# A change to a kernel

A Trainium2 kernel in raw Bass. Each change is traced through the code before it is run; then its result is given, and at the end why.

## The inputs

From the reference program:

~~~python
kernel_name = 'mk_gnn_resnorm_d4_gnn_r32_586bf6'
~~~

The reference program's inputs, by name, type and shape:

~~~text
x: float32 [3125, 128]
src: int32 [53125]
dst: int32 [53125]
edge_attr_128: float32 [53125, 128]
L0_gnn_eps1: float32 []
L0_gnn_w1a: float32 [128, 128]
L0_gnn_b1a: float32 [128]
L0_gnn_g1: float32 [128]
L0_gnn_bt1: float32 [128]
L0_gnn_w1b: float32 [128, 128]
L0_gnn_b1b: float32 [128]
L0_gnn_eps2: float32 []
L0_gnn_w2a: float32 [128, 128]
L0_gnn_b2a: float32 [128]
L0_gnn_g2: float32 [128]
L0_gnn_bt2: float32 [128]
L0_gnn_w2b: float32 [128, 128]
L0_gnn_b2b: float32 [128]
L1_gnn_msg_W1: float32 [384, 128]
L1_gnn_msg_b1: float32 [128]
L1_gnn_msg_W2: float32 [128, 128]
L1_gnn_msg_b2: float32 [128]
L1_gnn_upd_W1: float32 [256, 128]
L1_gnn_upd_b1: float32 [128]
L1_gnn_upd_W2: float32 [128, 128]
L1_gnn_upd_b2: float32 [128]
L1_gnn_ln_gamma: float32 [128]
L1_gnn_ln_beta: float32 [128]
L2_gnn_W1: float32 [3, 256, 256]
L2_gnn_b1: float32 [3, 256]
L2_gnn_gamma: float32 [3, 256]
L2_gnn_beta: float32 [3, 256]
L2_gnn_W2: float32 [3, 128, 256]
L2_gnn_b2: float32 [3, 128]
L3_gnn_W1: float32 [128, 128]
L3_gnn_b1: float32 [128]
L3_gnn_W2: float32 [128, 128]
L3_gnn_b2: float32 [128]
~~~

## The kernel

This version passes the check below. Parts that the changes do not touch are left out, as marked.

~~~python
from contextlib import ExitStack
import numpy as np
import concourse.bass as bass
from concourse import mybir
F32 = mybir.dt.float32
I32 = mybir.dt.int32
BF16 = mybir.dt.bfloat16
FP16 = mybir.dt.float16
FP8 = mybir.dt.float8e4
I8 = mybir.dt.int8
ALU = mybir.AluOpType
ACT = mybir.ActivationFunctionType
AX = mybir.AxisListType
D = 128
N_NODES = 3125
N_TILES = -(-N_NODES // D)
NP = N_TILES * D
# ... lines 18 to 21 left out
EP = NG * GE
WIN = 64
N_WIN = NP // WIN
# ... lines 25 to 28 left out
ADJ_WIN = 20
# ... lines 30 to 33 left out
SPILLS = 5
# ... lines 35 to 38 left out
N_LAYERS2 = 3
WIDE_FROM = WIN
HALVES = (slice(0, N_TILES // 2), slice(N_TILES // 2, N_TILES))
FIRST_ENDS = (512, 1024, 1536, 2048, 2432, 2752, NP)
NODES_PER_GROUP = N_NODES * GE / N_EDGES
FIRST_FROM = [-(-b // NODES_PER_GROUP) + 2 for b in FIRST_ENDS[:-1]] + [NG]
FIRST_FROM = [int(g) for g in FIRST_FROM]
FIRST_SPANS = list(zip((0,) + FIRST_ENDS[:-1], FIRST_ENDS))
N_FIRST = len(FIRST_ENDS)
def first_steps():
    last = N_FIRST - 1
    beside = [[] for _ in range(NG)]
    for b in range(last):
        steps = [(b, p, t) for p in (0, 1, 2, None) for t in range(N_TILES)]
        begin, end = FIRST_FROM[b] + 1, min(FIRST_FROM[b + 1] + 1, NG)
        for n, step in enumerate(steps):
# ... lines 55 to 69 left out
ONE_BY_ONE = ["consts", "loaded_sp", "loaded_gam", "loaded_act", "setup_to_pe", "setup_to_dve", "lane_set", "loaded_idx", "windows_set",
              "irregular_set", "act_done", "dve_done", "cleared",
              "e_relu", "idx_lo", "idx_hi", "idx_all", "oh_off", "oh_sq", "msg", "tabd_cast", "tabd_rest", "oh", "oh_x", "mm_x", "add_x", "pre_x", "adj_zero", "key_oh", "lane_sq", "lane_oh",
              "lane_mm", "deg_sum", "deg_mm", "deg_out", "adj_spill",
# ... lines 74 to 80 stand in the diff
         "pre_in": UNROLL, "pre_out": UNROLL, "adj_back": SPILLS}
class Turn:
    def __init__(self, bank, mm, free, out):
        self.bank, self.mm, self.free, self.out = bank, mm, free, out
# ... lines 85 to 91 left out
    def add(self, **counts):
        for name, k in counts.items():
            self.n[name] = self[name] + k
# ... lines 95 to 97 left out
    def turns(self, emptied_by):
        out = []
        for e in emptied_by:
            k = self.turn % 4
            self.turn += 1
            name = {"a": "turn_act", "d": "turn_dve"}[e]
            self.add(turn_mm=1, **{name: 1})
            out.append(Turn(k, self["turn_mm"], self.emptied[k], (name, self[name])))
            self.emptied[k] = out[-1].out
        return out
# ... lines 108 to 110 left out
        self.add(oh=NG, sc_mm=NG, sc_add=NG, oh_x=NG * (N_WIN - 1), mm_x=NG * (N_WIN - 1), add_x=NG * (N_WIN - 1))
    def windows(self):
        self.add(win_out=NG + 1, win_t=NG + 1, sc_add=LAG)
# ... lines 114 to 116 left out
        self.sem, self.n = sem, 0
    def did(self, ins):
        ins.then_inc(self.sem, 1)
        self.n += 1
        return self.n
def build(nc, x_n, x_t, e_t, src_g, idx_g, dst_p, dst_row, src_p, weights, cols, rows, eps, gammas, out):
    with ExitStack() as ctx:
        def sb(name, shape, dt=F32):
            return ctx.enter_context(nc.sbuf_tensor(name, shape, dt))
# ... lines 126 to 131 left out
        ident = sb("ident", [D, D])
        ident_h = sb("ident_h", [D, D], BF16)
        ones = sb("ones", [D, D])
        ones_h = sb("ones_h", [D, 1], FP16)
        eps_c = sb("eps_c", [D, 1])
        node_no = sb("node_no", [D, D])
        win_off = sb("win_off", [D, N_WIN])
        node_col_i = sb("node_col_i", [D, 1], I32)
        dst_rel = sb("dst_rel", [D, NG * GC])
        w0_i = sb("w0_i", [1, LAG + NG], I32)
# ... lines 142 to 147 stand in the diff
        deg, gam_row = deg_all[0:1, :], deg_all[:, 0:N_LAYERS2 * 2 * D]
        tA = sb("tA", [D, NP])
        tN = sb("tN", [D, N_TILES, 2 * D])
        part2 = sb("part2", [D, N_TILES, D], BF16)
        vec = sb("vec", [D, 4 * N_TILES])
# ... lines 153 to 166 left out
        def ring(shape, dt=F32, parts=D):
            at, n = used[0], int(np.prod(shape))
# ... lines 169 to 177 left out
        xT = ring([NP])
# ... lines 179 to 192 left out
        psum = ctx.enter_context(nc.psum_tensor("psum", [D, 8, 512], F32))
        banks, acc_ps, st_ps, x_ps = psum[:, 0:4, :], psum[:, 4:6, :], psum[:, 6, :], psum[:, 7, :]
# ... lines 195 to 224 left out
        S = {name: ctx.enter_context(nc.semaphore(name)) for name in names}
        def W(name):
            at, width = WEIGHTS[name]
            return w_all[:, at:at + width]
        def col(name):
            i = COLS.index(name)
            return col_all[:, i:i + 1]
        def row(name):
            i = ROWS.index(name)
            return row_all[:, i * D:(i + 1) * D]
        def blocks():
            return [(a, min(a + 512, NP)) for a in range(0, NP, 512)]
        def quads():
            return [(t0, min(4, N_TILES - t0)) for t0 in range(0, N_TILES, 4)]
# ... lines 239 to 241 left out
        N_BLOCKS = len(blocks())
        ALTERNATE = "adadada"
# ... lines 244 to 248 left out
        a0, a1 = acc[:, 0, :], acc[:, 1, :]
# ... lines 250 to 252 left out
        y3 = tN[:, :, 0:D]
# ... lines 254 to 257 left out
        sums1 = [(a0, D)]
        sums2 = [(a0, D), (a1, D)]
        node_sums = chan[:, 22:22 + N_BLOCKS]
        msg_col = chan[:, 30:31]
        chan_of = [chan[:, 2 * k:2 * k + 2] for k in range(10)]
# ... lines 263 to 270 stand in the diff
        def edge_ps(j):
            return banks[:, 2 * (j % 2):2 * (j % 2) + 2, :].rearrange("p b f -> p (b f)")
# ... lines 273 to 275 left out
        def count_again(T, first=False):
# ... lines 277 to 280 left out
            T.add(part_cast=6, part_rest=4, again_done=1, again_ready=1, sc_mm=NG, sc_add=NG, oh=NG, cleared=1, oh_x=NG * (N_WIN - 1), mm_x=NG * (N_WIN - 1),
                  add_x=NG * (N_WIN - 1), table_again=16)
            T.ring("slot_in", 16 * TRIPS)
            T.ring("rows_again", 16 * GC * TRIPS)
# ... lines 285 to 290 stand in the diff
            T.ring("slot_in", 64 * UNROLL // E_SLOTS * TRIPS)
            T.ring("rows_in", 16 * GC * TRIPS)
# ... lines 293 to 307 left out
        def idx_at(j, k):
            at = j % (UNROLL // 2) * GC
# ... lines 310 to 329 left out
        def sp_load_e(sp, T, g, j, of=None):
# ... lines 331 to 334 left out
        def e_value(T, i, j, loads=1):
# ... lines 336 to 352 left out
        def dve_wide(dve, T, wide, g, sums):
            with dve.If(wide > 0):
                with dve.Fori(1, N_WIN) as k:
                    at = g * (N_WIN - 1) + k
# ... lines 357 to 382 left out
        def pe_window(pe, T, g, j, halves):
            pe.wait_ge(S["oh"], T["oh"] + g + 1)
            pe.wait_ge(S["win_out"], T["win_out"] + g)
            for c in range(GC):
                at = (c % 2) * WIN
# ... lines 388 to 402 left out
        def dve_window(dve, T, a, w0, slot, halves):
            dve.wait_ge(S["win_t"], T["win_t"] + a - (LAG - 2))
            dve.wait_ge(S["sc_add"], T["sc_add"] + a)
            to = acc[:, 0:halves, bass.ds(w0, WIN)]
            dve.tensor_tensor(to, to, window_ps(slot)[:, 0:halves * WIN].rearrange("p (h n) -> p h n", h=halves), ALU.add
                              ).then_inc(S["sc_add"], 1)
        def dense_out(eng, T):
            for b, (lo, hi) in enumerate(blocks()):
                if b % 2 == 0 and eng is nc.scalar:
                    eng.wait_ge(S["block_mm"], T["block_mm"] + b + 1)
                    eng.activation(a0[:, lo:hi], psum[:, b, 0:hi - lo], ACT.Identity, scale=BYTES_PER_ONE).then_inc(S["block_a"], 1)
                if b % 2 == 1 and eng is nc.vector:
                    eng.wait_ge(S["block_mm"], T["block_mm"] + b + 1)
                    eng.tensor_scalar(a0[:, lo:hi], psum[:, b, 0:hi - lo], BYTES_PER_ONE, None, ALU.mult).then_inc(S["block_d"], 1)
        BLOCK_HALVES = (slice(0, 512 * (N_BLOCKS // 2)), slice(512 * (N_BLOCKS // 2), NP))
        def pe_product(pe, turns, terms, halves_of=None):
            for n_, (k, (a, b)) in enumerate(zip(turns, blocks())):
                if k.free:
                    pe.wait_ge(S[k.free[0]], k.free[1])
                if halves_of and n_ in (0, N_BLOCKS // 2):
                    pe.wait_ge(S[halves_of[0]], halves_of[1] + (2 if n_ else 1))
                for n, (lhs, rhs) in enumerate(terms):
                    mm = pe.matmul(banks[:, k.bank, 0:b - a], lhs, rhs[:, a:b], start=(n == 0), stop=(n == len(terms) - 1))
                mm.then_inc(S["turn_mm"], 1)
        def act_product(act, turns, to, func, bias, sums=None):
            for n, (k, (a, b)) in enumerate(zip(turns, blocks())):
                act.wait_ge(S["turn_mm"], k.mm)
                if sums is None:
                    act.activation(to[:, a:b], banks[:, k.bank, 0:b - a], func, bias=bias).then_inc(S["turn_act"], 1)
                else:
                    end = min(b, N_NODES)
                    if end < b:
# ... lines 435 to 446 stand in the diff
        def act_empty(act, turns, to, spans):
            for k, (t0, n) in zip(turns, spans):
                if k.out[0] == "turn_act":
                    act.wait_ge(S["turn_mm"], k.mm)
                    act.copy(*to(k.bank, t0, n)).then_inc(S["turn_act"], 1)
        def dve_empty(dve, turns, to, spans):
            for k, (t0, n) in zip(turns, spans):
                if k.out[0] == "turn_dve":
                    dve.wait_ge(S["turn_mm"], k.mm)
# ... lines 456 to 461 stand in the diff
            def pair(bank, t0, n):
                return tN[:, t0:t0 + n, at:at + width], banks[:, bank, 0:n * width].rearrange("p (t f) -> p t f", f=width)
            return pair
        def wait_turns(eng, turns):
            for name in ("turn_act", "turn_dve"):
# ... lines 467 to 476 stand in the diff
                mm.then_inc(S["turn_mm"], 1)
        def sp_table(sp, turns, table, width, at=0):
            stored = 0
            for n_, (t0, n) in enumerate(table_quads(width)):
                if t0 + n - stored >= 8 or t0 + n == N_TILES:
                    wait_turns(sp, turns[max(0, n_ - 1):n_ + 1])
                    sp.dma_start(table[stored * D:(t0 + n) * D, :].rearrange("(t p) f -> p t f", p=D),
                                 tN[:, stored:t0 + n, at:at + width]).then_inc(S["table_w"], 16)
                    stored = t0 + n
        def pe_program(pe):
# ... lines 487 to 501 left out
            def first_step(b, p, t):
# ... lines 503 to 510 left out
                else:
                    if t == 0:
                        pe.wait_ge(S["part_cast"], 2 * p + 2)
# ... lines 514 to 519 left out
            for g in range(NG):
# ... lines 521 to 530 left out
                for n, (b, p, t) in enumerate(BESIDE[g]):
                    if n == 0 or (p, t) == (0, 0):
                        pe.wait_ge(S["adj_add"], T["adj_add"] + 2 * FIRST_FROM[b])
                    first_step(b, p, t)
# ... lines 535 to 550 stand in the diff
                pe.wait_ge(S["cleared"], T["cleared"] + 1)
                if with_degrees:
                    pe.matmul(st_ps[:, 0:N_TILES], v_row[:, :], ones[0:1, 0:N_TILES], start=True, stop=False,
# ... lines 554 to 572 left out
            pe.matmul(x_ps[:, 0:1], ones[:, :], small[:, 14:15], start=True, stop=True).then_inc(S["bad_mm"], 1)
# ... lines 574 to 601 left out
                count_again(T)
            def gin(wa, wb, fold=False):
# ... lines 604 to 613 stand in the diff
            def turn_tA():
                product = T["turn_act"]
                pe_turn_tiles(pe, T.turns(ALTERNATE), lambda t: tA[:, t * D:(t + 1) * D], product)
            def turn_xN():
                pe.wait_ge(S["xn_ready"], T["xn_ready"] + 1)
                T.add(xn_ready=1)
                pe_turn_tiles(pe, T.turns(ALTERNATE), lambda t: xN[:, t, :])
            pe.wait_ge(S["again_done"], T["again_done"])
            pe.wait_ge(S["loaded_act"], 16 * 8)
            gin("w1a", "w1b")
            turn_tA()
            again(degrees=True)
            gin("w2a", "w2b", True)
            turn_tA()
            turn_xN()
            pe.wait_ge(S["xt_ready"], 1)
# ... lines 630 to 663 left out
            pe_turn_window(pe, T, NG, (NG + 1) % 2, 1)
            count_block1(T)
# ... lines 666 to 675 stand in the diff
                pe.wait_ge(S["pre"], T["pre"] + g - 1)
                for c in range(GC):
                    mm = pe.matmul(banks[:, 2 * (j % 2) + c // 2, (c % 2) * 256:(c % 2) * 256 + 256],
                                   e_ring[:, j % E_SLOTS, c * D:(c + 1) * D], W(f"ee{l}"), start=True, stop=True)
                mm.then_inc(S["ve_mm"], 1)
# ... lines 681 to 688 stand in the diff
                    mm = pe.matmul(st_ps[0:1, 0:2 * D], outdeg[:, t:t + 1], tN[:, t, :], start=(t == 0), stop=False)
                mm.then_inc(S["st_mm"], 1)
# ... lines 691 to 697 left out
                pe.matmul(st_ps[0:1, 0:2 * D], e_total[:, :], W(f"ee{l}"), start=False, stop=True).then_inc(S["st_mm"], 1)
# ... lines 699 to 707 left out
                pe.matmul(x_ps[:, 0:2 * D], ones[:, :], low_diag, start=True, stop=True).then_inc(S["spread_mm"], 1)
                pe.wait_ge(S["shift_ready"], T["shift_ready"] + 1)
                pe.matmul(x_ps[0:1, 2 * D:3 * D], SH[:, 0:1], W(f"eo_lo{l}"), start=True, stop=False)
                pe.matmul(x_ps[0:1, 2 * D:3 * D], SH[:, 1:2], W(f"eo_hi{l}"), start=False, stop=True).then_inc(S["vrow_mm"], 1)
# ... lines 712 to 721 left out
                pe_turn_window(pe, T, NG, (NG + 1) % 2, 2)
                count_sum2(T)
# ... lines 724 to 733 stand in the diff
                pe_product(pe, T.turns("a" * N_BLOCKS), [(W(w), a0)])
                turn_tA()
        def dve_program(dve):
            T = Tally()
            v = Steps(S["dve_done"])
            dve.wait_ge(S["consts"], 8)
            v.did(dve.tensor_copy(node_no[:, :], scratch[:, 512:640].bitcast(I32)))
# ... lines 741 to 746 stand in the diff
            dve.wait_ge(S["loaded_idx"], 16 * 2)
            dve.wait_ge(v.sem, v.did(dve.tensor_copy(dst_rel[:, :], dst_i)))
            big, neg = scratch[:, 0:NG * GC], scratch[:, 2560:2560 + NG * GC]
            dve.wait_ge(v.sem, v.did(dve.tensor_scalar(neg, dst_rel[:, :], 0.0, 4.0 * NP, ALU.is_lt, ALU.mult)))
# ... lines 751 to 759 left out
            dve.wait_ge(v.sem, v.did(dve.tensor_reduce(ends[:, 0:2], x_ps[0:NG, 0:2 * D].rearrange("p (k f) -> p k f", k=2), AX.X, ALU.min)))
            dve.wait_ge(v.sem, v.did(dve.tensor_reduce(ends[:, 2:4], x_ps[0:NG, 2 * D:4 * D].rearrange("p (k f) -> p k f", k=2), AX.X, ALU.max)))
            v.did(dve.tensor_tensor(small[0:NG, 1:2], ends[:, 0:1], ends[:, 1:2], ALU.min))
            v.did(dve.tensor_tensor(small[0:NG, 2:3], ends[:, 2:3], ends[:, 3:4], ALU.max))
            dve.wait_ge(v.sem, v.did(dve.tensor_tensor(small[0:NG, 24:26], ends[:, 2:4], ends[:, 0:2], ALU.subtract)))
            dve.wait_ge(v.sem, v.did(dve.tensor_tensor(small[0:NG, 3:4], small[0:NG, 2:3], small[0:NG, 1:2], ALU.subtract)))
            v.did(dve.tensor_scalar(small[0:NG, 24:26], small[0:NG, 24:26], float(ADJ_WIN), None, ALU.is_ge))
            dve.wait_ge(v.sem, v.did(dve.tensor_scalar(small[0:NG, 4:5], small[0:NG, 3:4], float(WIDE_FROM), None, ALU.is_ge)))
            line, early = small[0:NG, 27:28], small[0:NG, 30:31]
            dve.wait_ge(v.sem, v.did(dve.tensor_scalar(line, line, NODES_PER_GROUP, -2 * NODES_PER_GROUP, ALU.mult, ALU.add)))
            dve.wait_ge(v.sem, v.did(dve.tensor_scalar(early, small[0:NG, 1:2], line, 0.5, ALU.subtract, ALU.is_lt)))
# ... lines 771 to 814 left out
            def add_counts(g, j):
                for k in range(2):
                    start = dve.value_load(adj_at_i[0:1, bass.ds(2 * g + k, 1)], min_val=0, max_val=N_NODES - 1)
                    to = counts[:, :, bass.ds(start, ADJ_WIN)]
# ... lines 819 to 861 left out
            dve.wait_ge(v.sem, v.did(dve.tensor_scalar(gam_row, gam_row, 0.0, 2.0, ALU.is_ge, ALU.mult)))
# ... lines 863 to 866 left out
            last.then_inc(S["signed"], 1)
            gather_again = dve.value_load(irregular[0:1, 0:1], min_val=0, max_val=4 * NG + 1)
            def sources(i, j):
                g = i * UNROLL + j
                at = lane_sq[:, 0, :]
# ... lines 872 to 879 left out
                dve.tensor_copy(at[:, 2 * GC:4 * GC], at[:, 0:2 * GC].bitcast(I32)).then_inc(S["src_step"], 1)
                dve.wait_ge(S["src_step"], 2 * g + 2)
                dve.tensor_tensor(lane_ring[:, 0, :, :], node_no[:, :].unsqueeze(1).to_broadcast([D, GC, D]),
                                  at[:, 2 * GC:3 * GC].unsqueeze(2).to_broadcast([D, GC, D]), ALU.is_equal)
                dve.tensor_tensor(lane_ring[:, 1, :, 0:N_TILES], node_no[:, 0:N_TILES].unsqueeze(1).to_broadcast([D, GC, N_TILES]),
                                  at[:, 3 * GC:4 * GC].unsqueeze(2).to_broadcast([D, GC, N_TILES]), ALU.is_equal
# ... lines 886 to 891 stand in the diff
                v_.then_inc(S["cleared"], 1)
                dve.wait_ge(S["cleared"], T["cleared"] + 1)
                dve.wait_ge(S["adj_spill"], 16 * SPILLS)
                if T["again_done"] > 1:
                    for k in range(SPILLS):
# ... lines 897 to 908 left out
            def not_gathered():
                for n, (name, k) in enumerate([("sc_mm", NG), ("sc_add", NG), ("oh", NG), ("cleared", 1)]
                                              + [(f"slot_in{j}", 16 * TRIPS) for j in range(UNROLL)]):
                    dve.memset(small[:, 32 + n:33 + n], 0.0).then_inc(S[name], k)
# ... lines 913 to 948 left out
            def turn_tA():
                turns = T.turns(ALTERNATE)
                dve_empty(dve, turns, to_nodes, quads())
                wait_turns(dve, turns)
            def again(src3, sources=False):
# ... lines 954 to 959 left out
                with dve.Else():
                    if sources:
                        for t in range(N_TILES):
                            dve.wait_ge(S["outdeg_set"], t)
                            dve.tensor_scalar(tN[:, :, D:2 * D], counts[:, t, :].rearrange("p (a b) -> p a b", b=D), 1.0, 0.0,
                                              ALU.mult, ALU.add, accum_out=outdeg[:, t:t + 1]).then_inc(S["outdeg_set"], 1)
                    not_gathered()
                    summed()
                dve.memset(small[:, 28:29], 0.0).then_inc(S["again_done"], 1)
                count_again(T)
            def norm(v3, tmp3):
                mean, var, std, inv = (vec[:, k * N_TILES:(k + 1) * N_TILES] for k in range(4))
                dve.wait_ge(v.sem, v.did(dve.tensor_reduce(mean, v3, AX.X, ALU.add)))
                dve.wait_ge(v.sem, v.did(dve.tensor_scalar(mean, mean, 1.0 / D, None, ALU.mult)))
                for h in HALVES:
                    dve.tensor_tensor(v3[:, h, :], v3[:, h, :], mean[:, h].unsqueeze(2).to_broadcast(
                        [D, h.stop - h.start, D]), ALU.subtract).then_inc(S["nrm_cent"], 1)
                for n, h in enumerate(HALVES):
                    dve.wait_ge(S["nrm_sq"], T["nrm_sq"] + n + 1)
                    last = dve.tensor_reduce(var[:, h], tmp3[:, h, :], AX.X, ALU.add)
                last.then_inc(S["nrm_var"], 1)
                dve.wait_ge(S["nrm_std"], T["nrm_std"] + 1)
                dve.wait_ge(v.sem, v.did(dve.reciprocal(inv, std)))
# ... lines 983 to 988 stand in the diff
                T.add(xn_ready=1)
            def turn_xN():
                turns = T.turns(ALTERNATE)
                dve.wait_ge(S["adj_spill"], 16 * SPILLS)
                dve_empty(dve, turns, to_xT, quads())
                wait_turns(dve, turns)
                dve.memset(xT[:, N_NODES:NP], 0.0).then_inc(S["xt_ready"], 1)
            dve.wait_ge(S["loaded_act"], 16 * 8)
            gin(0, tA, "g1", "bt1")
            turn_tA()
            again(y3, True)
            gin(1, tA, "g2", "bt2")
# ... lines 1001 to 1006 stand in the diff
            dve_empty(dve, T.turns(ALTERNATE), to_table(D), quads())
            for k, (t0, n) in zip(T.turns("d" * N_BLOCKS), quads()):
                dve.wait_ge(S["turn_mm"], k.mm)
                o, s = to_table(D, D)(k.bank, t0, n)
                dve.tensor_tensor(o, s, row("msg_b1").unsqueeze(1).to_broadcast([D, n, D]), ALU.add
                                  ).then_inc(S["turn_dve"], 1)
            dve.wait_ge(S["turn_act"], T["turn_act"])
            dve.wait_ge(S["turn_dve"], T["turn_dve"])
# ... lines 1015 to 1018 left out
            dve.memset(small[:, 0:1], 0.0).then_inc(S["pass_ready"], 1)
            def one_hot_T(i, j):
# ... lines 1021 to 1026 left out
                for k in range(2):
# ... lines 1028 to 1034 left out
                    dve.tensor_tensor(rest, of, part, ALU.subtract).then_inc(S["tabd_rest"], 1)
            def add1(i, j):
# ... lines 1037 to 1046 left out
                dve.tensor_tensor(a, a, banks[:, 2 * (j % 2), :].rearrange("p (c f) -> p c f", f=D),
                                  ALU.add).then_inc(S["pre"], 1)
                w0 = dve_window_start(dve, g - LAG)
# ... lines 1050 to 1055 stand in the diff
                for j in range(UNROLL):
                    one_hot_T(i, j + 1)
# ... lines 1058 to 1060 left out
                    one_hot_T(TRIPS - 1, j + 1)
                add1(TRIPS - 1, j)
# ... lines 1063 to 1077 stand in the diff
                dve_empty(dve, T.turns("adadadadadada"), to_table(2 * D), table_quads(2 * D))
                dve.wait_ge(S["turn_act"], T["turn_act"])
                dve.wait_ge(v.sem, v.n)
                dve.memset(small[:, 0:1], 0.0).then_inc(S["pass_ready"], 1)
                v.did(dve.memset(acc[:, 0, GC * 2 * D:NP], 0.0))
                v.did(dve.memset(acc[:, 1, :], 0.0))
                dve.wait_ge(v.sem, v.did(dve.tensor_scalar(SG, gam, 0.0, 2.0, ALU.is_ge, ALU.mult)))
                dve.wait_ge(v.sem, v.did(dve.tensor_scalar(SG, SG, -1.0, None, ALU.add)))
                v.did(dve.tensor_tensor(B1, SG, b1, ALU.mult))
                dve.wait_ge(v.sem, v.did(dve.tensor_tensor(AB, SG, gam, ALU.mult)))
                dve.wait_ge(v.sem, v.did(dve.tensor_scalar(AB, AB, TINY, None, ALU.max)))
                dve.wait_ge(v.sem, v.did(dve.reciprocal(PER, AB)))
                dve.wait_ge(v.sem, v.did(dve.tensor_tensor(PER, PER, bet, ALU.mult)))
                dve.wait_ge(v.sem, v.did(dve.tensor_scalar(PER, PER, -1.0, None, ALU.mult)))
# ... lines 1092 to 1134 left out
                dve.wait_ge(v.sem, v.did(dve.tensor_tensor(SH, SH, CS, ALU.mult)))
# ... lines 1136 to 1154 left out
                dve.memset(small[:, 0:1], 0.0).then_inc(S["out_w_ready"], 1)
                for a in range(NG, NG + LAG):
                    dve_window(dve, T, a, dve_window_start(dve, a - LAG), (a + LAG) % 2, 2)
                count_sum2(T)
# ... lines 1159 to 1167 stand in the diff
                turn_tA()
            add_and_norm()
        def act_program(act):
# ... lines 1171 to 1174 left out
            for to, of in ins:
                act.dma_start(to, of).then_inc(S["loaded_act"], 16)
            act.wait_ge(S["loaded_sp"], 16 * 3)
            for h in HALVES:
                act.copy(parts[0][:, h, :], xN[:, h, :]).then_inc(S["part_cast"], 1)
            act.wait_ge(S["consts"], 8)
            act.wait_ge(S["lane_set"], 1)
            def lane_trips(lo, hi):
                with act.Fori(lo, hi) as i:
                    for j in range(UNROLL):
# ... lines 1185 to 1187 left out
                        for c in range(GC):
                            sq = act.activation(lane_sq[:, 0, c * D:(c + 1) * D], node_no[:, :], ACT.Square,
                                                bias=lane[:, bass.ds(g * GC + c, 1)])
# ... lines 1191 to 1225 left out
            def gin(ba, bb, func):
                c = chan
                act_product(act, T.turns("a" * N_BLOCKS), a1, ACT.Identity, col(ba), node_sums)
                act.wait_ge(S["turn_act"], T["turn_act"])
# ... lines 1230 to 1236 left out
                for h in BLOCK_HALVES:
                    act.activation(a0[:, h], a1[:, h], ACT.Relu, bias=c[:, 6:7], scale=c[:, 5:6]).then_inc(S["gin_hid"], 1)
# ... lines 1239 to 1244 stand in the diff
                wait_turns(act, turns)
            def turn_xN():
                act.wait_ge(S["adj_spill"], 16 * SPILLS)
                act_empty(act, T.turns(ALTERNATE), to_xT, quads())
            def again(src3, degrees=False):
                for h in HALVES:
                    act.copy(parts[0][:, h, :], src3[:, h, :]).then_inc(S["part_cast"], 1)
# ... lines 1252 to 1254 left out
                act.wait_ge(S["part_cast"], T["part_cast"] + 6)
# ... lines 1256 to 1263 left out
            def norm(v3, tmp3):
                mean, var, std, inv = (vec[:, k * N_TILES:(k + 1) * N_TILES] for k in range(4))
                for n, h in enumerate(HALVES):
                    act.wait_ge(S["nrm_cent"], T["nrm_cent"] + n + 1)
                    act.activation(tmp3[:, h, :], v3[:, h, :], ACT.Square).then_inc(S["nrm_sq"], 1)
                act.wait_ge(S["nrm_var"], T["nrm_var"] + 1)
                act.activation(std, var, ACT.Sqrt, bias=eps_c[:, 0:1], scale=1.0 / D).then_inc(S["nrm_std"], 1)
                count_norm(T)
# ... lines 1272 to 1315 left out
                    cast_tabd(TRIPS - 1, j + 1)
                silu1(TRIPS - 1, j, False)
# ... lines 1318 to 1328 stand in the diff
                act_empty(act, T.turns("adadadadadada"), to_table(2 * D), table_quads(2 * D))
                act.wait_ge(S["pass_ready"], T["pass_ready"] + 1)
# ... lines 1331 to 1336 left out
                def keep(i, j, store):
# ... lines 1338 to 1347 left out
                    act.activation(sq_ps, p, ACT.Square).then_inc(S["sq"], 1)
# ... lines 1349 to 1353 left out
                for j in range(UNROLL):
                    if j + 1 < UNROLL:
                        relu_e(TRIPS - 1, j + 1)
                    if j + 2 == UNROLL:
                        act.wait_ge(S["e_relu"], T["e_relu"] + NG)
                        act.activation(e_sums[:, :], e_sums[:, :], ACT.Identity, accum_out=e_total[:, :]).then_inc(S["e_total"], 1)
# ... lines 1360 to 1363 left out
                act.copy(sums_row[:, 0:2 * D], st_ps[0:1, 0:2 * D]).then_inc(S["stat_in"], 1)
                act.wait_ge(S["stat_var"], T["stat_var"] + 1)
                act.activation(CS, VAR, ACT.Sqrt, bias=eps_c[:, 0:1]).then_inc(S["stat_std"], 1)
                act.wait_ge(S["low_ready"], T["low_ready"] + 1)
                count_stats(T)
                with act.Fori(0, TRIPS) as i:
                    for j in range(UNROLL):
                        g = i * UNROLL + j
                        act.wait_ge(S["oh_off"], T["oh_off"] + g + 1)
                        act.activation(off_ring[:, j % 2, :], off_ring[:, j % 2, :], ACT.Square).then_inc(S["oh_sq"], 1)
# ... lines 1374 to 1376 left out
                        act.activation(oh_ring[:, j % OH_SLOTS, :, :].rearrange("p c n -> p (c n)"), off_ring[:, j % 2, :],
                                       ACT.Relu, bias=ones[:, 0:1], scale=-1.0).then_inc(S["oh"], 1)
# ... lines 1379 to 1391 stand in the diff
            norm(xN[:, :, :], y3)
        def pool_program(pool):
            T = Tally()
            for q, (name, k) in enumerate(PRIMED.items()):
                pool.memset(small[:, 16 + q:17 + q], 0.0).then_inc(S[name], k)
            pool.memset(small[:, 0:1], 0.0).then_inc(S["consts"], 1)
# ... lines 1398 to 1402 left out
            pool.memset(ones[:, :], 1.0).then_inc(S["consts"], 1)
            pool.memset(eps_c[:, :], EPS).then_inc(S["consts"], 1)
            pool.memset(ident[:, :], 0.0).then_inc(S["consts"], 1)
# ... lines 1406 to 1481 left out
        def sp_program(sp):
# ... lines 1483 to 1536 left out
            with sp.Fori(1, TRIPS) as i:
                for j in range(UNROLL):
# ... lines 1539 to 1548 stand in the diff
                sp_table(sp, T.turns("adadadadadada"), tab2, 2 * D)
                for j in range(UNROLL // 2, UNROLL):
# ... lines 1551 to 1563 left out
                with sp.Fori(1, TRIPS) as i:
                    for j in range(UNROLL):
                        g = i * UNROLL + j
                        sp.wait_ge(S["sc_mm"], T["sc_mm"] + g - (UNROLL - 1))
                        sp.nop(nofuse=True)
                        sp.dma_start(m_ring[j].rearrange("p c f -> p (c f)"),
# ... lines 1570 to 1586 stand in the diff
            sp.wait_ge(S["out_w"], 32)
        pool_program(nc.gpsimd)
# ... lines 1589 to 1592 left out
def kernel(**inputs):
# ... lines 1594 to 1602 left out
    src = padded(a["src"], (EP,), NP - 1).reshape(NG, GC, D)
# ... lines 1604 to 1640 left out
~~~

## The check

Each version is built for the chip and then run in the instruction-level simulator with its race detector on. The run must end, and the outputs must be finite and agree with the reference within bounds. A version can fail by a data race, a semaphore race, a deadlock, NaN or inf, wrong values, a read of memory that it has not written, or a refusal by the build. The simulator fills memory that was never written with NaN and refuses most reads of bytes that still belong to an earlier tile. The race detector takes semaphore waits and drains, with what follows from them, as order. Queue order serves between TensorE's matmuls and transposes, except in the row-tile case below; on another engine it does not order a compute instruction's write after an earlier compute instruction's read, whatever the distance. It also counts as data races, when nothing orders them, two engines on one PSUM bank and 32-partition quadrant, reads included; two matmuls from different row tiles of one tiling mode into one bank and quadrant; and two Pool instructions in which different Q7 cores both read or both write the same 16 partitions, the cores being counted from each operand's start partition. A wait on an engine's compute instruction covers its earlier compute instructions. Most reads of SBUF or PSUM bytes last written under another tensor's name are refused, padding included.

## Change 1, to the kernel above

~~~diff
--- before.py
+++ after.py
@@ -74,7 +74,7 @@
               "bad_lane", "bad_mm", "block_mm", "block_a", "block_d",
               "turn_mm", "turn_act", "turn_dve", "table_w", "table_again", "out_w",
               "part_cast", "part_rest", "again_ready", "again_done", "fold_turn", "fold_cols", "fold_mm", "folded", "gin_in", "gin_mean", "gin_coef", "gin_hid",
-              "nrm_cent", "nrm_sq", "nrm_var", "nrm_std", "xn_ready", "xt_ready", "acc_ready",
+              "lnw_ready", "nrm_cent", "nrm_sq", "nrm_var", "nrm_std", "xn_ready", "xt_ready", "acc_ready",
               "spread_diag", "spread_mm", "signed", "pass_ready", "stat_in", "stat_mm", "stat_var", "stat_std",
               "low_ready", "shift_ready", "vrow_mm", "st_mm", "outdeg_set", "e_total", "src_mm", "src_oh", "src_step", "out_w_ready"]
 RINGS = {"rows_in": UNROLL, "rows_again": UNROLL, "rows_x": UNROLL, "slot_in": E_SLOTS,
@@ -142,6 +142,8 @@
         any_wide = sb("any_wide", [1, 1], I32)
         small = sb("small", [D, 64])
         diag = sb("diag", [D, D])
+        centre = sb("centre", [D, D])
+        ln_cols = sb("ln_cols", [D, 3])
         xN = sb("xN", [D, N_TILES, D])
         acc = sb("acc", [D, 2, NP])
         deg_all = sb("deg_all", [D, NP])
@@ -263,8 +265,6 @@
         SG, AB, B1, MEAN, EX2, VAR, CS, SH, LOW, PER = chan_of
         def chan_cols(l):
             return [col_all[:, COLS.index(f"{k}{l}0"):COLS.index(f"{k}{l}0") + 2] for k in ("g", "bt", "b")]
-        def layer_func(l):
-            return ACT.Relu if l < N_LAYERS2 - 1 else ACT.Identity
         def window_ps(slot):
             return banks[:, 2 * slot + 1, 0:2 * WIN]
         sq_ps = acc_ps.rearrange("p b f -> p (b f)")
@@ -285,6 +285,8 @@
             T.banks_empty()
         def count_gin(T):
             T.add(gin_in=2, gin_mean=1, gin_coef=1, gin_hid=2)
+        def count_norm_cols(T):
+            T.add(nrm_sq=N_BLOCKS, nrm_cent=N_BLOCKS)
         def count_norm(T):
             T.add(nrm_cent=2, nrm_sq=2, nrm_var=1, nrm_std=1)
         def count_block1(T):
@@ -435,12 +437,20 @@
                         act.activation(to[:, end:b], banks[:, k.bank, end - a:b - a], func, bias=bias)
                     act.activation(to[:, a:end], banks[:, k.bank, 0:end - a], func, bias=bias, accum_out=sums[:, n:n + 1]
                                    ).then_inc(S["turn_act"], 1)
-        def pe_turn_tiles(pe, turns, tile, product=None):
+        def pe_columns(pe, turns, lhs, rhs, ready):
+            for n, (k, (a, b)) in enumerate(zip(turns, blocks())):
+                if k.free:
+                    pe.wait_ge(S[k.free[0]], k.free[1])
+                pe.wait_ge(S[ready[0]], ready[1] + n + 1)
+                pe.matmul(banks[:, k.bank, 0:b - a], lhs, rhs[:, a:b], start=True, stop=True).then_inc(S["turn_mm"], 1)
+        def pe_turn_tiles(pe, turns, tile, product=None, ready=None):
             for n_, (k, (t0, n)) in enumerate(zip(turns, quads())):
                 if k.free:
                     pe.wait_ge(S[k.free[0]], k.free[1])
                 if product is not None:
                     pe.wait_ge(S["turn_act"], product - N_BLOCKS + n_ + 1)
+                if ready is not None:
+                    pe.wait_ge(S[ready[0]], ready[1] + n_ + 1)
                 for q in range(n):
                     mm = pe.transpose(banks[:, k.bank, q * D:(q + 1) * D], tile(t0 + q), ident[:, :])
                 mm.then_inc(S["turn_mm"], 1)
@@ -456,6 +466,8 @@
                     dve.tensor_copy(*to(k.bank, t0, n)).then_inc(S["turn_dve"], 1)
         def to_nodes(bank, t0, n):
             return tN[:, t0:t0 + n, 0:D], banks[:, bank, 0:n * D].rearrange("p (t f) -> p t f", f=D)
+        def to_xN(bank, t0, n):
+            return xN[:, t0:t0 + n, :], banks[:, bank, 0:n * D].rearrange("p (t f) -> p t f", f=D)
         def to_xT(bank, t0, n):
             return xT[:, t0 * D:(t0 + n) * D], banks[:, bank, 0:n * D]
         def to_table(width, at=0):
@@ -467,10 +479,12 @@
                 last = [k.out[1] for k in turns if k.out[0] == name]
                 if last:
                     eng.wait_ge(S[name], last[-1])
-        def pe_table(pe, turns, src, rhs, width):
+        def pe_table(pe, turns, src, rhs, width, ready=None):
             for k, (t0, n) in zip(turns, table_quads(width)):
                 if k.free:
                     pe.wait_ge(S[k.free[0]], k.free[1])
+                if ready is not None:
+                    pe.wait_ge(S[ready[0]], ready[1] + (t0 + n - 1) * D // 512 + 1)
                 for q in range(n):
                     mm = pe.matmul(banks[:, k.bank, q * width:(q + 1) * width], src[:, (t0 + q) * D:(t0 + q + 1) * D],
                                    rhs, start=True, stop=True)
@@ -535,16 +549,17 @@
             count_first(T)
             def dense(back=False):
                 for step in range(3 * N_TILES):
-                    p, t = divmod(step, N_TILES)
-                    if t in (0, HALVES[1].start):
-                        pe.wait_ge(S["part_cast"], T["part_cast"] + 2 * p + (2 if t else 1))
+                    p, at = divmod(step, N_TILES)
+                    t = (at + N_TILES // SPILLS) % N_TILES if back and p == 0 else at
+                    if at == 0 or t == HALVES[1].start:
+                        pe.wait_ge(S["part_cast"], T["part_cast"] + 2 * p + (2 if at else 1))
                     if back and p == 0 and t % (N_TILES // SPILLS) == 0:
                         pe.wait_ge(S[f"adj_back{t // (N_TILES // SPILLS)}"], 16)
-                    if p == 0 and t == 0:
+                    if p == 0 and at == 0:
                         pe.wait_ge(S["adj_add"], T["adj_add"])
                     for b, (lo, hi) in enumerate(blocks()):
                         mm = pe.matmul(psum[:, b, 0:hi - lo], parts[p][:, t, :], adj[:, t, lo:hi],
-                                       start=(p == 0 and t == 0), stop=(p == 2 and t == N_TILES - 1))
+                                       start=(p == 0 and at == 0), stop=(p == 2 and t == N_TILES - 1))
                         if p == 2 and t == N_TILES - 1:
                             mm.then_inc(S["block_mm"], 1)
             def gathered(with_degrees):
@@ -604,10 +619,14 @@
                 pe_product(pe, T.turns("a" * N_BLOCKS), [(W(wa), a0)], ("gin_in", T["gin_in"]))
                 if fold:
                     pe.transpose(st_ps[:, 0:D], W("msg_2"), ident[:, :])
-                    pe.transpose(st_ps[:, D:2 * D], row("msg_b2"), ident[:, :]).then_inc(S["fold_turn"], 1)
+                    pe.transpose(st_ps[:, D:2 * D], row("msg_b2"), ident[:, :])
+                    pe.transpose(x_ps[:, 0:D], row("ln_g"), ident[:, :])
+                    pe.transpose(x_ps[:, D:2 * D], row("ln_b"), ident[:, :]).then_inc(S["fold_turn"], 1)
                 pe_product(pe, T.turns("a" * N_BLOCKS), [(W(wb), a0)], ("gin_hid", T["gin_hid"]))
                 if fold:
-                    pe.wait_ge(S["fold_cols"], 2)
+                    pe.wait_ge(S["fold_cols"], 4)
+                    pe.matmul(x_ps[:, 2 * D:2 * D + 1], centre[:, :], ln_cols[:, 1:2], start=True, stop=True)
+                    pe.matmul(x_ps[:, 2 * D + 1:2 * D + 2], centre[:, :], col("upd_b2"), start=True, stop=True)
                     pe.matmul(st_ps[:, 2 * D:3 * D], diag[:, :], W("upd_a"), start=True, stop=True)
                     pe.matmul(st_ps[0:1, 3 * D:4 * D], msg_col, W("upd_a"), start=True, stop=True).then_inc(S["fold_mm"], 1)
                 count_gin(T)
@@ -666,10 +685,13 @@
             pe.wait_ge(S["sc_add"], T["sc_add"])
             pe.wait_ge(S["folded"], 2)
             pe_product(pe, T.turns("a" * N_BLOCKS), [(W("upd_x"), xT), (W("msg_2"), a0), (row("msg_b2")[0:1, :], deg[:, :])])
-            pe.wait_ge(S["turn_act"], T["turn_act"])
-            pe_product(pe, T.turns("a" * N_BLOCKS), [(W("upd_2"), a1)])
-            turn_tA()
-            turn_xN()
+            product = T["turn_act"] - N_BLOCKS
+            pe_columns(pe, T.turns("d" * N_BLOCKS), W("upd_2"), a1, ("turn_act", product))
+            pe.wait_ge(S["lnw_ready"], 1)
+            pe_columns(pe, T.turns("a" * N_BLOCKS), ones[:, :], a0, ("nrm_sq", T["nrm_sq"]))
+            pe_columns(pe, T.turns("d" * N_BLOCKS), diag[:, :], tA, ("nrm_cent", T["nrm_cent"]))
+            count_norm_cols(T)
+            pe_columns(pe, T.turns("a" * N_BLOCKS), ones[:, :], a1, ("nrm_sq", T["nrm_sq"]))
             def edge2(l, i, j):
                 g = i * UNROLL + j
                 pe.wait_ge(S["e_relu"], T["e_relu"] + g + 1)
@@ -681,8 +703,10 @@
             for l in range(N_LAYERS2):
                 if l == 0:
                     pe.wait_ge(S["signed"], 1)
-                    pe.wait_ge(S["xt_ready"], 2)
-                pe_table(pe, T.turns("adadadadadada"), tA if l else xT, W(f"eh{l}"), 2 * D)
+                pe_table(pe, T.turns("adadadadadada"), tA if l else xT, W(f"eh{l}"), 2 * D,
+                         None if l else ("nrm_cent", T["nrm_cent"]))
+                if l == 0:
+                    count_norm_cols(T)
                 pe.wait_ge(S["pass_ready"], T["pass_ready"] + 1)
                 pe.wait_ge(S["outdeg_set"], N_TILES)
                 for t in range(N_TILES):
@@ -724,10 +748,12 @@
                 pe.wait_ge(S["out_w_ready"], T["out_w_ready"] + 1)
                 pe.wait_ge(S["acc_ready"], T["acc_ready"] + 1)
                 T.add(acc_ready=1, out_w_ready=1)
-                pe_product(pe, T.turns("a" * N_BLOCKS),
+                pe_product(pe, T.turns(("d" if l == N_LAYERS2 - 1 else "a") * N_BLOCKS),
                            [(W(f"eo_lo{l}"), a0), (W(f"eo_hi{l}"), a1), (v_row[:, :], deg[:, :])])
                 pe.wait_ge(S["turn_act"], T["turn_act"])
-            turn_tA()
+            pe_columns(pe, T.turns("a" * N_BLOCKS), ones[:, :], a0, ("nrm_sq", T["nrm_sq"]))
+            pe_turn_tiles(pe, T.turns(ALTERNATE), lambda t: tA[:, t * D:(t + 1) * D], ready=("nrm_cent", T["nrm_cent"]))
+            count_norm_cols(T)
             for n, w in enumerate(("sage1", "sage2")):
                 again(back=n == 0)
                 pe.wait_ge(S["again_done"], T["again_done"])
@@ -741,6 +767,7 @@
             v.did(dve.tensor_copy(key_no, scratch[:, 512:512 + ADJ_COLS].bitcast(I32)))
             v.did(dve.tensor_copy(win_off[:, :], scratch[:, 0:N_WIN].bitcast(I32)))
             v.did(dve.memset(ones_h[:, :], 1.0))
+            v.did(dve.tensor_scalar(centre[:, :], ident[:, :], 1.0 / D, None, ALU.subtract))
             v.did(dve.tensor_copy(ident_h[:, :], ident[:, :]))
             v.did(dve.tensor_copy(small[:, 27:28], node_col_i[:, :]))
             v.did(dve.tensor_tensor(fold[:, :], ident[:, 0:WIN], ident[:, WIN:2 * WIN], ALU.add))
@@ -886,6 +913,7 @@
                                   ).then_inc(S["src_oh"], 1)
             def gathered(sums, with_sources=False):
                 if with_sources:
+                    dve.wait_ge(S["signed"], 1)
                     dve.memset(v_row[:, :], 0.0)
                 for array, m in sums:
                     v_ = dve.memset(array[0:m, :], 0.0)
@@ -983,6 +1011,22 @@
                 dve.wait_ge(S["nrm_cent"], T["nrm_cent"] + 2)
                 count_norm(T)
                 return dve.tensor_tensor(v3, v3, inv.unsqueeze(2).to_broadcast([D, N_TILES, D]), ALU.mult)
+            def add_columns(turns, to, bias, plus):
+                for k, (a, b) in zip(turns, blocks()):
+                    dve.wait_ge(S["turn_mm"], k.mm)
+                    if bias is None:
+                        add = dve.tensor_tensor(to[:, a:b], plus[:, a:b], banks[:, k.bank, 0:b - a], ALU.add)
+                    else:
+                        add = dve.scalar_tensor_tensor(out=to[:, a:b], in0=banks[:, k.bank, 0:b - a], scalar=bias,
+                                                       in1=plus[:, a:b], op0=ALU.add, op1=ALU.add)
+                    add.then_inc(S["turn_dve"], 1)
+            def scale_columns(turns, columns, std, to, nodes=NP):
+                for k, (a, b) in zip(turns, blocks()):
+                    end = min(b, nodes)
+                    dve.wait_ge(S["turn_act"], k.out[1])
+                    dve.wait_ge(v.sem, v.did(dve.reciprocal(std[:, a:b], std[:, a:b])))
+                    dve.tensor_tensor(to[:, a:end], columns[:, a:end], std[:, a:end], ALU.mult).then_inc(S["nrm_cent"], 1)
+                count_norm_cols(T)
             def add_and_norm():
                 dve.wait_ge(v.sem, v.did(dve.tensor_tensor(xN[:, :, :], xN[:, :, :], y3, ALU.add)))
                 norm(xN[:, :, :], y3).then_inc(S["xn_ready"], 1)
@@ -1001,6 +1045,8 @@
             dve.wait_ge(S["fold_turn"], 1)
             dve.tensor_copy(diag[:, :], st_ps[:, 0:D]).then_inc(S["fold_cols"], 1)
             dve.tensor_copy(msg_col, st_ps[:, D:D + 1]).then_inc(S["fold_cols"], 1)
+            for n in range(2):
+                dve.tensor_copy(ln_cols[:, n:n + 1], x_ps[:, n * D:n * D + 1]).then_inc(S["fold_cols"], 1)
             turn_tA()
             add_and_norm()
             turn_xN()
@@ -1050,6 +1096,18 @@
                 dve_wide(dve, T, wide, g, sums1)
                 dve_one_hot(dve, T, g, j)
                 dve_window(dve, T, g, w0, (j + LAG) % 2, 1)
+            dve.wait_ge(S["fold_mm"], 1)
+            dve.tensor_scalar(diag[:, :], centre[:, :], ln_cols[:, 0:1], None, ALU.mult)
+            v.did(dve.tensor_copy(ln_cols[:, 2:3], x_ps[:, 2 * D:2 * D + 1]))
+            v.did(dve.tensor_copy(col("upd_b2"), x_ps[:, 2 * D + 1:2 * D + 2]))
+            last_l = N_LAYERS2 - 1
+            for n, w in enumerate((W("upd_2"), W(f"eo_lo{last_l}"), W(f"eo_hi{last_l}"), row(f"eo_b{last_l}"))):
+                mean = vec[:, n:n + 1]
+                dve.wait_ge(v.sem, v.did(dve.tensor_reduce(mean, w, AX.X, ALU.add)))
+                dve.wait_ge(v.sem, v.did(dve.tensor_scalar(mean, mean, -1.0 / D, None, ALU.mult)))
+                v.did(dve.tensor_scalar(w, w, mean, None, ALU.add))
+            dve.wait_ge(v.sem, v.n)
+            dve.memset(small[:, 0:1], 0.0).then_inc(S["lnw_ready"], 1)
             one_hot_T(0, 0)
             dve.wait_ge(v.sem, v.did(dve.memset(a0, 0.0)))
             with dve.Fori(0, TRIPS - 1) as i:
@@ -1063,15 +1121,12 @@
             for a in range(NG, NG + LAG):
                 dve_window(dve, T, a, dve_window_start(dve, a - LAG), (a + LAG) % 2, 1)
             count_block1(T)
-            for _ in range(2):
-                T.turns("a" * N_BLOCKS)
-            turn_tA()
-            dve.wait_ge(v.sem, v.did(dve.tensor_tensor(y3, y3, xN[:, :, :], ALU.add)))
-            dve.wait_ge(v.sem, v.did(norm(y3, tN[:, :, D:2 * D])))
-            dve.wait_ge(v.sem, v.did(dve.tensor_tensor(y3, y3, row("ln_g").unsqueeze(1).to_broadcast([D, N_TILES, D]), ALU.mult)))
-            dve.wait_ge(v.sem, v.did(dve.tensor_tensor(y3, y3, row("ln_b").unsqueeze(1).to_broadcast([D, N_TILES, D]), ALU.add)))
-            add_and_norm()
-            turn_xN()
+            T.turns("a" * N_BLOCKS)
+            add_columns(T.turns("d" * N_BLOCKS), tA, col("upd_b2"), xT)
+            scale_columns(T.turns("a" * N_BLOCKS), tA, a1, tA)
+            add_columns(T.turns("d" * N_BLOCKS), a0, ln_cols[:, 2:3], xT)
+            scale_columns(T.turns("a" * N_BLOCKS), a0, tA, xT, N_NODES)
+            dve.wait_ge(S["nrm_cent"], T["nrm_cent"])
             for l in range(N_LAYERS2):
                 gam, bet, b1 = chan_cols(l)
                 v.did(dve.memset(sq_acc, 0.0))
@@ -1159,9 +1214,13 @@
                 dve.wait_ge(S["sc_add"], T["sc_add"])
                 dve.memset(small[:, 0:1], 0.0).then_inc(S["acc_ready"], 1)
                 T.add(acc_ready=1, out_w_ready=1)
-                wait_turns(dve, T.turns("a" * N_BLOCKS))
-            turn_tA()
-            add_and_norm()
+                if l < N_LAYERS2 - 1:
+                    wait_turns(dve, T.turns("a" * N_BLOCKS))
+            add_columns(T.turns("d" * N_BLOCKS), tA, None, xT)
+            scale_columns(T.turns("a" * N_BLOCKS), tA, a1, tA)
+            turns = T.turns(ALTERNATE)
+            dve_empty(dve, turns, to_xN, quads())
+            wait_turns(dve, turns)
             for n in range(2):
                 again(xN[:, :, :] if n == 0 else y3)
                 T.turns("a" * N_BLOCKS)
@@ -1239,6 +1298,16 @@
                 act_product(act, T.turns("a" * N_BLOCKS), tA, func, col(bb))
                 T.add(act_done=2)
                 count_gin(T)
+            def squares(turns, columns, to):
+                for n, (k, (a, b)) in enumerate(zip(turns, blocks())):
+                    act.wait_ge(S["turn_dve"], k.out[1])
+                    act.activation(to[:, a:b], columns[:, a:b], ACT.Square).then_inc(S["nrm_sq"], 1)
+            def deviations(turns, to):
+                for k, (a, b) in zip(turns, blocks()):
+                    act.wait_ge(S["turn_mm"], k.mm)
+                    act.activation(to[:, a:b], banks[:, k.bank, 0:b - a], ACT.Sqrt, bias=eps_c[:, 0:1], scale=1.0 / D
+                                   ).then_inc(S["turn_act"], 1)
+                count_norm_cols(T)
             def turn_tA():
                 turns = T.turns(ALTERNATE)
                 act_empty(act, turns, to_nodes, quads())
@@ -1318,11 +1387,10 @@
             act_window(act, T, NG, (NG + 1) % 2, 1)
             count_block1(T)
             act_product(act, T.turns("a" * N_BLOCKS), a1, ACT.Silu, col("upd_b1"))
-            act_product(act, T.turns("a" * N_BLOCKS), tA, ACT.Identity, col("upd_b2"))
-            turn_tA()
-            norm(y3, tN[:, :, D:2 * D])
-            norm(xN[:, :, :], y3)
-            turn_xN()
+            squares(T.turns("d" * N_BLOCKS), tA, a0)
+            deviations(T.turns("a" * N_BLOCKS), a1)
+            squares(T.turns("d" * N_BLOCKS), a0, a1)
+            deviations(T.turns("a" * N_BLOCKS), tA)
             for l in range(N_LAYERS2):
                 for half in range(2):
                     act_idx(act, half * UNROLL // 2, 1)
@@ -1379,13 +1447,15 @@
                         act_window(act, T, g, (j + 1) % 2, 2)
                 act_window(act, T, NG, (NG + 1) % 2, 2)
                 count_sum2(T)
-                act_product(act, T.turns("a" * N_BLOCKS), tA, layer_func(l), 0.0)
+                if l < N_LAYERS2 - 1:
+                    act_product(act, T.turns("a" * N_BLOCKS), tA, ACT.Relu, 0.0)
                 T.add(acc_ready=1, out_w_ready=1)
-            turn_tA()
-            norm(xN[:, :, :], y3)
+            squares(T.turns("d" * N_BLOCKS), tA, a0)
+            deviations(T.turns("a" * N_BLOCKS), a1)
+            turns = T.turns(ALTERNATE)
+            act_empty(act, turns, to_xN, quads())
+            wait_turns(act, turns)
             for n, b in enumerate(("sage_b1", "sage_b2")):
-                if n == 0:
-                    act.wait_ge(S["xn_ready"], 3)
                 again(xN[:, :, :] if n == 0 else y3)
                 act_product(act, T.turns("a" * N_BLOCKS), tA, ACT.Relu, col(b))
                 turn_tA()
@@ -1539,10 +1609,8 @@
                     g = i * UNROLL + j
                     load1(g, j)
             count_block1(T)
-            for _ in range(2):
-                T.turns("a" * N_BLOCKS)
-            for _ in range(2):
-                T.turns(ALTERNATE)
+            for emptied_by in "adada":
+                T.turns(emptied_by * N_BLOCKS)
             for l in range(N_LAYERS2):
                 for j in range(UNROLL // 2):
                     sp_load_e(sp, T, j, j, j + UNROLL)
@@ -1570,17 +1638,20 @@
                                      pre_dram[bass.ds(g, 1), :, :].rearrange("a p k -> (a p) k")
                                      ).then_inc(S[f"pre_in{j}"], 16)
                 count_sum2(T)
-                T.turns("a" * N_BLOCKS)
+                added = T.turns(("d" if l == N_LAYERS2 - 1 else "a") * N_BLOCKS)
+            T.turns("a" * N_BLOCKS)
             T.turns(ALTERNATE)
             sp.wait_ge(S["sc_add"], T["sc_add"])
-            for k in range(SPILLS):
+            for k in [*range(1, SPILLS), 0]:
+                if k == 0:
+                    wait_turns(sp, added)
                 part = slice(k * N_TILES // SPILLS, (k + 1) * N_TILES // SPILLS)
                 sp.dma_start(adj[:, part, :], adj_kept[:, part, :]).then_inc(S[f"adj_back{k}"], 16)
             for n in range(2):
                 again(xN[:, :, :] if n == 0 else y3)
                 T.turns("a" * N_BLOCKS)
                 T.turns(ALTERNATE)
-            sp.wait_ge(S["xn_ready"], 4)
+            sp.wait_ge(S["xn_ready"], 2)
             full = N_NODES // D
             sp.dma_start(out[0:full * D, :].rearrange("(t p) f -> p t f", p=D), xN[:, 0:full, :]).then_inc(S["out_w"], 16)
             sp.dma_start(out[full * D:N_NODES, :], xN[0:N_NODES - full * D, full, :]).then_inc(S["out_w"], 16)
~~~

### Trace

1. The diff, in order.
   - Names and storage: new semaphore `lnw_ready`; new SBUF `centre` [128,128] and `ln_cols` [128,3]; `layer_func` removed; `count_norm_cols` adds 7 to `nrm_sq` and to `nrm_cent`.
   - PE helpers: `pe_columns`, plus `ready` arguments on `pe_turn_tiles` and `pe_table`. `to_xN` is new.
   - `dense`: tile order for `back`, p = 0.
   - `gin` fold: two transposes into `x_ps`, two single-column products, `fold_cols` 4.
   - PE after block 1: column norms on banks 0-3 instead of two turns. `pe_table` waits on `nrm_cent`. The last product is emptied by "d", followed by a column norm and a transpose into `xN`.
   - DVE: `centre`, a `signed` wait, `add_columns`, `scale_columns`, `ln_cols` copies, and in-place centring of `upd_2`, `eo_lo2`, `eo_hi2`, `eo_b2`.
   - ACT: `squares` and `deviations`; one `xn_ready` wait removed.
   - SP: turn counts, `adj_back` order 1..4 then 0, final `xn_ready` 2.

2. Arithmetic. `centre` is `ident - 1/D`, which is symmetric. The mean of `upd_2` over its free axis is removed, and `upd_b2` is multiplied by `centre`. `xT` holds an already normalised x, so `tA` is centred. `diag` becomes centre[k,m]·g[k], so its product is centre·(g·tA), and `ln_cols[:, 2:3]` is centre·ln_b. `ones` sums the squares over the 128 partitions, and `Sqrt` uses `scale=1.0 / D` with the eps bias, as the old norm did. The values agree.

3. Fold operands. Is `x_ps` written while DVE reads it? PE waits `fold_cols` 4, reached after the second `ln_cols` copy, before its single-column products. DVE waits `fold_mm` 1 before it overwrites `diag` and reads `x_ps[:, 2 * D:2 * D + 1]`. The Trainium skill states that matmuls complete in program order, so `fold_mm` on the last one covers the column products. Closed.

4. `dense` with `back`. There are 25 tiles, so for p = 0 t runs 5..24, 0..4. At at=0, t=5, it waits `part_cast` +1 and `adj_back1`. At at=7, t=12, it waits +2. At at=20, t=0, it waits `adj_back0`. `start` falls at at=0 and `stop` at p=2, t=24. SP loads part 0 only after `wait_turns(sp, added)`, hence after the DVE reads of `xT` in the last `add_columns`. The place of `xT` in the ring is in left-out lines, and nothing printed contradicts it.

5. Turn counts. With 7 blocks, SP's `"adada"` matches d (upd_1's a first), that is a,d,a,d,a on PE, DVE and ACT. At the end "d" turns for the last layer, then "a", then ALTERNATE, matches on all four. `xn_ready` is now raised by the first `add_and_norm` and one after the sage layers, and SP waits 2.

6. The upd_2 columns. `product = T["turn_act"] - N_BLOCKS` is taken after the first product's turns, so block n waits for exactly its own Silu write of `a1`. DVE's add waits `k.mm`; ACT's square waits `k.out[1]` on `turn_dve`. The square overwrites `a0`, which PE read in the first product; that read precedes the upd_2 matmul in PE's order. Closed.

7. Who orders the `ones` product after the squares? PE runs `pe_columns(pe, T.turns("a" * N_BLOCKS), ones[:, :], a0, ("nrm_sq", T["nrm_sq"]))`, and block n waits for `T["nrm_sq"] + n + 1`. `T` is a tally per program.
   - The semaphore: after the gin pair DVE and ACT run one `add_and_norm`/`norm`. There ACT does `act.activation(tmp3[:, h, :], ...).then_inc(S["nrm_sq"], 1)` for both halves and DVE increments `nrm_cent` twice. Both stand at 2 before block 1.
   - The tallies: in the printed lines `count_norm(T)`, adding 2 to each, is called inside `norm` of DVE and `norm` of ACT. PE's path is `gin`, `turn_tA`, `again`, `gin`, `turn_tA`, `turn_xN`. `gin` calls `count_gin`, which has no nrm entry; `turn_xN` adds only `xn_ready=1`.
   - The diff adds only `count_norm_cols(T)` on PE, after the first two of these waits have taken their base. Before the change PE never waited on `nrm_sq` or `nrm_cent`, so no printed old line required such a count.
   - On the printed lines PE's base is 0.

8. Numbers for that base. Block 0 waits `nrm_sq` >= 1 and block 1 waits >= 2, both already true from the old norm. Block 2 waits >= 3, met by the square of block 0; block 6 waits >= 7, met by the square of block 4. ACT's square of block n brings the semaphore to 3 + n, so PE is two squares early throughout.

9. Does another wait close it? `k.free` for block 0 names the emptying of the bank four turns back, which is DVE's add of block 3 in the d turns. That orders PE after DVE wrote `tA` blocks 0..3, not after ACT's `Square` into `a0[:, 0:512]`. ACT waits only for add 0, and nothing from ACT returns to DVE before then. `lnw_ready` is raised by DVE before the pass. For blocks 4..6 `k.free` is `turn_act` of deviations 0..2; ACT issues those after all seven squares, so these blocks are covered. Blocks 0 to 3 are left: PE reads a square still unordered against it.

10. The same base serves the others. `diag` on `tA` waits `nrm_cent` >= n + 1 where the true count is 3 + n. PE's read of `tA[:, 0:512]` is then not ordered with DVE's in-place multiply; its free waits reach ACT's deviations only. The `pe_table` reads of `xT` and the final `ones` and transposes inherit the shift of 2.

11. Remaining WAR checks. Deviations write `a1` after a `turn_mm` that follows every upd_2 matmul. DVE's reciprocal waits `turn_act`, and the multiply waits on `v.sem`. The second `scale_columns` writes `xT` up to 3125, so the zero pad set before `xt_ready` survives. ACT's `wait_turns` on both names replaces the removed `xn_ready` wait. No deadlock appears: the shifted waits are only too low.

12. Weighing. The left-out PE lines between `xt_ready` and `pe_turn_window` could hold a tally of the earlier norm, which would close step 7. Nothing printed calls for one there. The first fault met is an unordered pair on `a0`: ACT's `Square` writing and TensorE reading as the moving operand. It is missing order on every schedule, whatever the timing. Stale values would be a later consequence, so the forecast is a data race.

Verdict before the run: it fails with a data race (chance of passing: 23 in 100).

### Result

The version failed with a data race.

~~~text
RaceCondition: Single-core race (core 0)
READ(acc) without proper synchronization with prior op WRITE(acc) which is Activation instruction #1179, but this READ is only synchronized with Activation instructions through #1178.
Prior Instruction I-6068 : ACT Activation wait:S[turn_dve]>=20 out=[dt.float32@acc_set:[[6400, 128], [1, 512]]] in=[dt.float32@tA_set:[[3200, 128], [1, 512]], 0, 1, 0] func=ActivationFunctionType.Square  update:S[nrm_sq]++1
Current Instruction I-19922 :  PE Matmult wait:S[nrm_sq]>=1 out=[dt.float32@psum_set+512:[[4096, 128], [1, 512]]] in=[dt.float32@acc_set:[[6400, 128], [1, 512]], dt.float32@ones_set:[[128, 128], [1, 128]]] start_tensor_calc=True stop_tensor_calc=True tile_size=(128, 128) tile_position=(0, 0)  update:S[turn_mm]++1
~~~

## Trying a fix

Steps 7 to 10 found this fault. Square I-6068 writes block 0 of `acc`; matmul I-19922 waits `S[nrm_sq]>=1`, so PE's base is 0 though the earlier norm raised 2. PE's tally must count that norm once, in `turn_xN`, which lifts every later `nrm_sq` and `nrm_cent` wait by 2.

~~~diff
--- before.py
+++ after.py
@@ -636,4 +636,5 @@
             def turn_xN():
                 pe.wait_ge(S["xn_ready"], T["xn_ready"] + 1)
+                count_norm(T)
                 T.add(xn_ready=1)
                 pe_turn_tiles(pe, T.turns(ALTERNATE), lambda t: xN[:, t, :])
~~~

PE now waits for 3 + n in the first column norm, 10 + n in the second and 17 + n in the last, for squares and scaled columns alike. These equal the increments by ACT and DVE, so no wait can starve. `turn_xN` runs once on PE, so the norm is counted once. The remaining risk is a second fault hidden behind this race, perhaps in the reuse of `xT`, `tN` or the spilled adjacency. Chance of passing: 84 in 100.

The patched version passed the check.

The run confirms that PE's missing count of the earlier norm was the fault; the patched version was not run on a chip. The patch cures it: each raised threshold asks for the block that PE reads, and neither a needed overlap nor a part of the change is given up. The one line also raises the `nrm_cent` bases of step 10, whose faults no run showed alone. The count need not stand in `turn_xN`, as the try says: made once anywhere in PE's program before the first column norm takes its base, it gives the same thresholds there and later.

## Why change 1 failed

The rule is in the code: a tally has to count every earlier increment of its semaphore before a threshold is formed from it. Before the change no printed line of PE waited on `nrm_sq` or `nrm_cent`; the norm ran on DVE and ACT, which count it, and `xn_ready` and turn counts ordered PE. A chip would be harmed too: the Trainium skill's overview says engines synchronise only through semaphores, so the matmul may read `a0` before the squares land.

The trace in hindsight. Steps 7 to 9 decided it, and they hold.

Step 5 is muddled where it says `"adada"` matches "d (upd_1's a first)": the norms' d, a, d, a follow the upd_1 a, giving a,d,a,d,a, so the stray "d" is wrong.

The doubt in step 12 about left-out PE lines is settled: the printed threshold of 1 shows that no unseen tally counted the earlier norm. Step 4 left the place of `xT` to unseen lines; the pass raises no complaint there in the simulator.

To carry over. When a change makes an engine wait for the first time on a semaphore that earlier phases already raise, check that this engine's own tally counts every earlier increment before the threshold is formed.
